# A change to a kernel

A Trainium2 kernel in raw Bass. Each change is traced through the code before it is run; then its result is given, and at the end why.

## The inputs

From the reference program:

~~~python
kernel_name = 'mk_decoder_postln_d1_seqx_r8_96b1c9'
~~~

The reference program's inputs, by name, type and shape:

~~~text
x: float32 [8, 128, 512]
ctx_1024: float32 [8, 128, 128]
mask_SxS2_ff0: float32 [128, 128]
L0_attn_attn_qkvw: float32 [512, 1536]
L0_attn_attn_qkvb: float32 [1536]
L0_attn_attn_ow: float32 [512, 512]
L0_attn_attn_ob: float32 [512]
L0_ffn_weight: float32 [512, 512]
L0_ffn_bias: float32 [512]
L0_ffn_gate_w: float32 [8, 512]
L0_ffn_in_channel_scale: float32 [8, 512]
L0_ffn_out_channel_scale: float32 [8, 512]
~~~

## The kernel

This version passes the check below. Parts that the changes do not touch are left out, as marked.

~~~python
from contextlib import ExitStack
import concourse.bass as bass
from concourse import mybir
F32 = mybir.dt.float32
F32R = mybir.dt.float32r
BF16 = mybir.dt.bfloat16
ALU = mybir.AluOpType
ACT = mybir.ActivationFunctionType
AX = mybir.AxisListType
P = 128
B = 8
GB = 2
NG = B // GB
TOK = GB * P
H = 512
KT = H // P
HEADS = 32
HD = H // HEADS
KVH = 8
HT = P // HD
E = 8
NPART = 3
# ... lines 23 to 121 stand in the diff
        def sb(name, shape, dt):
            return es.enter_context(nc.sbuf_tensor(name, shape, dt))
        def sem(name):
            return es.enter_context(nc.semaphore(name))
# ... lines 126 to 140 left out
        idf = sb("idf", [P, P], F32)
# ... lines 142 to 147 left out
        xb = sb("xb", [P, GB, H], F32)
        xH = sb("xH", [P, KT, TOK], F32R)
        xL = sb("xL", [P, KT, TOK], F32R)
# ... lines 151 to 153 left out
        kp = sb("kp", [P, NPART, KT, TOK], BF16)
        wide_a = sb("wide_a", [P, 2, H], F32)
        va = sb("va", [P, GB, HEADS, VW], F32)
        pa = sb("pa", [P, NP, H], F32)
        nma = sb("nma", [P, GB, HEADS], F32)
# ... lines 159 to 172 stand in the diff
        wide_b = sb("wide_b", [P, 2, H], F32)
        vx = sb("vx", [P, GB, KVH, VW], F32)
        pb = sb("pb", [P, NP, H], F32)
        nmb = sb("nmb", [P, GB, HEADS], F32)
        npb = sb("npb", [P, GB, NPART, HEADS], BF16)
        nrb = sb("nrb", [P, 2, HEADS], F32)
        mrb = sb("mrb", [NPART * HEADS, GB, P], BF16)
# ... lines 180 to 187 stand in the diff
        sl = sb("sl", [P, GB], F32)
        rl = sb("rl", [P, GB], F32)
        rt = sb("rt", [P, GB, E], F32)
        rtH = sb("rtH", [P, GB, E], F32R)
# ... lines 192 to 194 left out
        def at(name, shape, dt, host, skip=0):
            return nc.alloc_sbuf_tensor_at(name, shape, dt, offset=nc.lookup_mloc(host).addr + skip)
        KB = 1024
        wraw = at("wraw", [P, KT, QBLK], F32, qs)
        oraw = at("oraw", [P, KT, H], F32, qx)
        fraw = at("fraw", [P, KT, H], F32, qx, 8 * KB)
# ... lines 201 to 224 stand in the diff
            return bank_b[rb.bank(*name)]
        ld_small, ld_mask, ld_ow, ld_fw, ld_cs = (sem(n) for n in ("ld_small", "ld_mask", "ld_ow", "ld_fw", "ld_cs"))
        ld_w = [sem(f"ld_w{k}") for k in range(3)]
        ld_vb, ld_ob, ld_fb = sem("ld_vb"), sem("ld_ob"), sem("ld_fb")
        idents, w_high, w_low = sem("idents"), sem("w_high"), sem("w_low")
        ow_high, ow_low, signs, masks = sem("ow_high"), sem("ow_low"), sem("signs"), sem("masks")
        scale_step, scales, ones_a, ones_b, picks = sem("scale_step"), sem("scales"), sem("ones_a"), sem("ones_b"), sem("picks")
# ... lines 232 to 237 left out
        ln_a, rstd_step_a, rstd_a, x1_made = sem("ln_a"), sem("rstd_step_a"), sem("rstd_a"), sem("x1_made")
        c_loaded, c_permuted, vx_made = sem("c_loaded"), sem("c_permuted"), sem("vx_made")
        bias_permuted = sem("bias_permuted")
        b_first, b_second, b_third = sem("b_first"), sem("b_second"), sem("b_third")
        c_first, c_second, c_third = sem("c_first"), sem("c_second"), sem("c_third")
        x_stored, c_stored, x_stacked, c_stacked = sem("x_stored"), sem("c_stored"), sem("x_stacked"), sem("c_stacked")
        max_split_b, max_parts_b, max_stacked_b = sem("max_split_b"), sem("max_parts_b"), sem("max_stacked_b")
        pv_b, recip_b = sem("pv_b"), sem("recip_b")
# ... lines 246 to 252 stand in the diff
            return ap.rearrange("p (m h d) -> p m h d", m=KT, d=HD)
        def tile_permuted(ap):
            return ap.rearrange("p (m d h) -> p m h d", m=KT, d=HD)
        def tokens(b):
            return slice(b * P, (b + 1) * P)
# ... lines 258 to 264 left out
        def _(sp):
            def load_x(i):
                sp.dma_start(x_in[:], x[GB * i:GB * (i + 1)].rearrange("b p f -> p b f")).then_inc(x_loaded, 16)
            def load_c(i):
                sp.dma_start(c_in[:], ctx_1024[GB * i:GB * (i + 1)].rearrange("b p f -> p b f")).then_inc(c_loaded, 16)
            def stack(dst, scratch, lows_first, done):
                n = 2 if lows_first else 0
                for row, first, last in ((0, 0, NPART), (3, n // 2, n // 2 + 2), (5, n, n + 1)):
                    src = scratch[first * HD:last * HD]
                    sp.dma_start(dst[row * HD:(row + last - first) * HD], src).then_inc(done, 16)
            load_x(0)
            wv = qkvw.rearrange("(kt p) n -> p kt n", p=P)
            sp.dma_start(wraw[:, :, 0:H], wv[:, :, 0:H]).then_inc(ld_w[0], 16)
            sp.dma_start(braw[:], qkvb[0:2 * H].rearrange("(t p) -> t p", p=P)).then_inc(ld_small, 16)
            sp.dma_start(graw[:], gate_w).then_inc(ld_small, 16)
            sp.dma_start(wraw[:, :, H:2 * H], wv[:, :, H:2 * H]).then_inc(ld_w[1], 16)
            sp.dma_start(wraw[:, :, 2 * H:3 * H], wv[:, :, 2 * H:3 * H]).then_inc(ld_w[2], 16)
# ... lines 282 to 299 stand in the diff
                        sp.wait_ge(a_third, 4 * i + 2)
                        sp.dma_start(scr_q[i].rearrange("(c d) h f -> (d h) c f", d=HD),
                                     qp[:].rearrange("p c m t -> p c (m t)")).then_inc(q_stored, 16)
                        sp.wait_ge(q_stored, 16 * (i + 1))
                        stack(qs[:].rearrange("r h m t -> r h (m t)"), scr_q[i], True, q_stacked)
                    elif thread == "A" and step == ["q", 3]:
                        sp.wait_ge(a_third, 4 * i + 4)
                        sp.dma_start(scr_k[i].rearrange("(c d) h f -> (d h) c f", d=HD),
# ... lines 308 to 329 stand in the diff
                        sp.dma_start(ks[SR:SM].rearrange("r h m t -> r (h m) t"),
                                     one_row[:].rearrange("r (o t) -> r o t", o=1).broadcast_to([NPART, HT * KT, TOK])).then_inc(rows_a, 16)
# ... lines 332 to 338 stand in the diff
            sp.wait_ge(out_stored, 16 * B)
        @block.gpsimd
        def _(pool):
            n = 0
            pool.memset(idf[:], 0.0).then_inc(ident_step, 1)
# ... lines 344 to 357 left out
            def split_max(i, b, ring, nm, np_, nr, steps_done, parts_done):
                base = 3 * (GB * i + b)
# ... lines 360 to 365 left out
                pool.wait_ge(steps_done, base + 3)
                pool.tensor_tensor(np_[:, b, 2, :], nr[:, 0, :], np_[:, b, 1, :], ALU.subtract).then_inc(parts_done, 1)
            def rstd(n, mv, rs, stats, step_done, done):
                pool.wait_ge(stats, 3 * n + 3)
                pool.tensor_scalar(rs[:, 0:1], mv[:, 1:2], EPS, None, ALU.add).then_inc(step_done, 1)
# ... lines 371 to 385 stand in the diff
                        j = step[1]
                        part, slot = (qp[:, 0], j) if j < 2 else (kp[:, 2], j - 2)
                        pool.wait_ge(a_second, 4 * i + j + 1)
                        mid = (qp if j < 2 else kp)[:, 1, 2 * slot:2 * slot + 2, :]
                        pool.tensor_tensor(part[:, 2 * slot:2 * slot + 2, :], wide_a[:, j % 2].rearrange("p (m t) -> p m t", m=2),
                                           mid, ALU.subtract).then_inc(a_third, 1)
# ... lines 392 to 405 stand in the diff
                        pool.wait_ge(c_second, ib + 1)
                        pool.tensor_tensor(cp[:, 2, :], rc[:], cp[:, 1, :], ALU.subtract).then_inc(c_third, 1)
# ... lines 408 to 410 left out
                        for b in range(GB):
                            pool.tensor_copy(vx[:, b, :, 0:HD], c_in[:, b, :].rearrange("p (g d) -> p g d", d=HD)).then_inc(vx_made, 1)
# ... lines 413 to 419 stand in the diff
                            pool.wait_ge(ld_fb, 16)
                        for b in range(GB):
                            pool.tensor_tensor(x2[:, b, :], x2[:, b, :], fbias[:], ALU.add).then_inc(x2_biased, 1)
                    elif thread == "B" and name == "is":
                        u = step[1]
                        pool.wait_ge(zh_made, 2 * ib + u + 1)
# ... lines 426 to 432 stand in the diff
                            pool.tensor_tensor(owL[:, kt, :], oraw[:, kt, :], owH[:, kt, :].bitcast(F32), ALU.subtract).then_inc(ow_low, 1)
        @block.scalar
        def _(act):
# ... lines 436 to 439 left out
            for k in range(4):
                act.dma_start(icr[k * E:(k + 1) * E], in_cs).then_inc(ld_cs, 16)
                act.dma_start(ocr[k * E:(k + 1) * E], out_cs).then_inc(ld_cs, 16)
            for blk in range(3):
                act.wait_ge(ld_w[blk], 16)
# ... lines 445 to 452 stand in the diff
                        ra.wait_full(act, i, *step)
                        act.activation(xH[:, 2 * u:2 * u + 2, :], pa_bank(*step)[:].rearrange("p (m t) -> p m t", m=2), ACT.Copy).then_inc(xh_made, 1)
                    elif thread == "A" and name == "q":
# ... lines 456 to 467 stand in the diff
                        last.then_inc(a_first, 1)
                    elif name == "st":
                        b, j = step[1:]
                        k, ring, bank, pr, pv, scale = ((i, ra, pa_bank, pa, pv_a, HD ** -0.5) if thread == "A"
# ... lines 472 to 479 left out
                    elif name == "pv" and step[2] % 4 == 3:
                        b, u = step[1], step[2] // 4
                        k, ring, bank, wide, pv = (i, ra, pa_bank, wide_a, pv_a) if thread == "A" else (ib, rb, pb_bank, wide_b, pv_b)
# ... lines 483 to 532 left out
        def _(dve):
            for blk in range(3):
                for kt in range(KT):
                    dve.wait_ge(w_high, KT * blk + kt + 1)
                    low, raw = w_views(wL, wraw, kt, blk)
                    high = wH[:, kt, blk * H:(blk + 1) * H].bitcast(F32)
# ... lines 539 to 554 stand in the diff
                        dve.wait_ge(xh_made, 2 * i + u + 1)
                        dve.tensor_tensor(xL[:, 2 * u:2 * u + 2, :], pa_bank(*step)[:].rearrange("p (m t) -> p m t", m=2),
                                          xH[:, 2 * u:2 * u + 2, :].bitcast(F32), ALU.subtract).then_inc(*ra.is_empty(*step))
                    elif thread == "A" and name == "q":
                        j = step[1]
                        parts, slot, hi = (qp, j, 2) if j < 2 else (kp, j - 2, 0)
# ... lines 561 to 563 left out
                        for m in range(2):
                            last = dve.scalar_tensor_tensor(wide_a[:, j % 2, m * TOK:(m + 1) * TOK], pa_bank(*step)[:, m * TOK:(m + 1) * TOK],
                                                            bqk[:, 2 * j + m:2 * j + m + 1], parts[:, hi, 2 * slot + m, :], ALU.add, ALU.subtract)
                        last.then_inc(*ra.is_empty(*step))
                        ra.wait_emptied(dve, i, *step)
                        dve.tensor_copy(parts[:, 1, 2 * slot:2 * slot + 2, :], wide_a[:, j % 2].rearrange("p (m t) -> p m t", m=2)).then_inc(a_second, 1)
# ... lines 570 to 576 stand in the diff
                                          pa_bank(*step)[:].rearrange("p (m h d) -> p m h d", m=KT, d=HD),
                                          vbias[:].rearrange("p (m h d) -> p m h d", m=KT, d=HD), ALU.add).then_inc(*ra.is_empty(*step))
# ... lines 579 to 583 left out
                    elif name == "mt":
                        b = step[1]
                        k, ring, bank, mr = (i, ra, pa_bank, mra) if thread == "A" else (ib, rb, pb_bank, mrb)
# ... lines 587 to 601 left out
                    elif thread == "A" and name == "op":
# ... lines 603 to 605 left out
                        dve.wait_ge(xb_made, n + 1)
                        dve.tensor_tensor(tile_permuted(x1[:, b, :]), by_head(pa_bank(*step)[:]), by_head(xb[:, b, :]), ALU.add).then_inc(*ra.is_empty(*step))
# ... lines 608 to 616 stand in the diff
                        v = wide_b[:, u].rearrange("p (m t) -> p m t", m=2)
                        dve.scalar_tensor_tensor(wide_b[:, u], pb_bank(*step)[:], HD ** -0.5, kp[:, 2, 2 * u:2 * u + 2, :].rearrange("p m t -> p (m t)"),
                                                 ALU.mult, ALU.subtract).then_inc(*rb.is_empty(*step))
                        rb.wait_emptied(dve, ib, *step)
                        dve.tensor_copy(kp[:, 1, 2 * u:2 * u + 2, :], v).then_inc(b_second, 1)
# ... lines 622 to 626 left out
                    elif thread == "B" and name == "s":
                        b, g = step[1:]
                        rb.wait_full(dve, ib, *step)
                        if g >= 2:
# ... lines 631 to 636 stand in the diff
                                                            ALU.add, ALU.min, nmb[:, b, col:col + 1])
                        last.then_inc(*rb.is_empty(*step))
                    elif thread == "B" and name == "ot":
# ... lines 640 to 648 left out
                        dve.tensor_tensor(x2[:, b, :].rearrange("p (u c r d) -> p u r c d", u=2, c=4, d=HD)[:, u], v[:, :, :, 0:HD],
                                          rd.broadcast_to([P, 4, 4, HD]), ALU.mult).then_inc(*rb.is_empty(*step))
                        if u == 1:
# ... lines 652 to 658 stand in the diff
                                          negate=True).then_inc(top_made, 1)
                    elif thread == "B" and name == "rr":
                        rb.wait_emptied(dve, ib, "rt")
# ... lines 662 to 679 left out
                    elif thread == "B" and name == "ff":
# ... lines 681 to 683 left out
                        rb.wait_emptied(dve, ib, "os", b)
                        dve.tensor_tensor(wide_b[:, b], pb_bank(*step)[:], osb[:], ALU.mult).then_inc(*rb.is_empty(*step))
# ... lines 686 to 692 stand in the diff
                        rb.wait_full(dve, 0, "small")
                        dve.tensor_copy(bqk[:], pb_bank("small")[:, 0:2 * KT])
                        dve.tensor_copy(gT[:], pb_bank("small")[:, P:P + KT * E].rearrange("p (k e) -> p k e", e=E)).then_inc(*rb.is_empty("small"))
                    elif thread == "C" and name == "mask":
# ... lines 697 to 720 left out
        def _(pe):
# ... lines 722 to 726 left out
            def project(dst, lefts, rights):
                for kt in range(KT):
                    (lh, ll), (rh, rl_) = lefts(kt), rights(kt)
                    pe.matmul(dst, lh, rh, start=kt == 0, stop=False)
                    pe.matmul(dst, lh, rl_, start=False, stop=False)
# ... lines 732 to 750 stand in the diff
                                kt = 2 * u + m
                                last = pe.transpose(dst[:, m * TOK + b * P:m * TOK + (b + 1) * P], x_in[:, b, kt * P:(kt + 1) * P], idf[:])
                        last.then_inc(*ra.is_full(*step))
                    elif thread == "A" and name == "q":
                        j = step[1]
# ... lines 756 to 762 stand in the diff
                            last = project(dst[:, m * TOK:(m + 1) * TOK],
                                           lambda kt: (wH[:, kt, col:col + P], wL[:, kt, col:col + P]),
                                           lambda kt: (xH[:, kt, :], xL[:, kt, :]))
# ... lines 766 to 772 stand in the diff
                    elif thread == "A" and name == "s":
# ... lines 774 to 777 left out
                        for m in range(KT):
                            last = pe.matmul(dst[:, m * P:(m + 1) * P], qs[0:SR, j, m, tokens(b)], ks[0:SR, j, m, tokens(b)], start=True, stop=True)
                        last.then_inc(*ra.is_full(*step))
# ... lines 781 to 787 stand in the diff
                    elif thread == "A" and name == "st":
# ... lines 789 to 795 stand in the diff
                        last.then_inc(*ra.is_full(*step))
                    elif thread == "A" and name == "pv":
# ... lines 798 to 816 left out
                    elif thread == "A" and name == "ct":
                        b = step[1]
                        ra.wait_emptied(pe, i, "ot", b, 0)
                        ra.wait_emptied(pe, i, "ot", b, 1)
                        for kt in range(KT):
                            last = pe.transpose(dst[:, kt * P:(kt + 1) * P], cx[:, kt * P:(kt + 1) * P], idf[:])
                        last.then_inc(*ra.is_full(*step))
# ... lines 824 to 840 stand in the diff
                        for b in range(GB):
                            last = pe.transpose(dst[:, tokens(b)], c_perm[:, b, :], idf[:])
# ... lines 843 to 853 stand in the diff
                        b, g = step[1:]
# ... lines 855 to 859 left out
                        d4 = dst[:].rearrange("p (r t) -> p r t", r=4)
# ... lines 861 to 867 stand in the diff
                        if g % 4 == 0:
                            rb.wait_free(pe, ib, "pv", b, g // 4)
                        dst = pb_bank("pv", b, g // 4)
                        rb.wait_emptied(pe, ib, "st", b, g)
# ... lines 872 to 937 left out
def kernel(**inputs):
# ... lines 939 to 944 left out
    for name in _INS:
        a = _np.ascontiguousarray(inputs[name])
        arrays[f"in_{name}_dram"] = a
        args.append(nc.dram_tensor(f"in_{name}_dram", a.shape, _mybir.dt.from_np(a.dtype), kind="ExternalInput").ap())
    args.append(nc.dram_tensor("out_0_dram", (B, P, H), F32, kind="ExternalOutput").ap())
    for name, heads, cols in (("scr_q", HT, KT * TOK), ("scr_k", HT, KT * TOK), ("scr_x", HT, KT * TOK), ("scr_c", KVH, TOK)):
        args.append(nc.dram_tensor(name, (NG, NPART * HD, heads, cols), BF16, kind="Internal").ap())
# ... lines 952 to 954 left out
~~~

## The check

Each version is built for the chip and then run in the instruction-level simulator with its race detector on. The run must end, and the outputs must be finite and agree with the reference within bounds. A version can fail by a data race, a semaphore race, a deadlock, NaN or inf, wrong values, a read of memory that it has not written, or a refusal by the build. The simulator fills memory that was never written with NaN and refuses most reads of bytes that still belong to an earlier tile.

## Change 1, to the kernel above

~~~diff
--- before.py
+++ after.py
@@ -23,99 +23,142 @@
 SR = 6 * HD
 SM = SR + NPART
 VW = 32
-NP = 4
+NP = 2
 EPS = 1e-5
 LOWEST = -3.0e38
 QBLK = 3 * H
 class Ring:
-    def __init__(self, full, empty, order, before=()):
+    def __init__(self, thread, full, empty, turns):
         self.full, self.empty = full, empty
-        self.unit = {}
-        uses, turn = [0] * 4, 0
-        placed = []
-        for name in before:
-            self.unit[name] = (turn % 3, uses[turn % 3], 0)
-            uses[turn % 3] += 1
-            turn += 1
-        turn = 0
-        for name in order:
-            k = 3 if name[0] == "pv" else turn % 3
-            turn += k < 3
-            placed.append((name, k))
-        per = [sum(1 for _, k in placed if k == n) for n in range(4)]
-        for name, k in placed:
-            self.unit[name] = (k, uses[k], per[k])
-            uses[k] += 1
+        self.slot = {}
+        self.count = {}
+        uses = [0] * 4
+        for t, steps in turns:
+            for th, lag, *name in steps:
+                if th == thread and name[0] in NOT_IN_RING or th != thread and (th != "C" or thread != "B"):
+                    continue
+                if th == "C" and name[0] not in ("small", "swt"):
+                    continue
+                if name[0] == "pv":
+                    if name[2] % 4:
+                        continue
+                    name = ["pv", name[1], name[2] // 4]
+                unit = tuple(name)
+                if unit not in self.slot:
+                    self.slot[unit] = (3, lag)
+                    if unit[0] != "pv":
+                        place = full_order(thread).index(unit) if th != "C" else ORDER_C.index(unit)
+                        self.slot[unit] = (place % 3, lag)
+                k = self.slot[unit][0]
+                self.count[unit, t] = uses[k]
+                uses[k] += 1
+    def before(self, i, unit):
+        lag = self.slot[unit][1]
+        if isinstance(i, int):
+            return self.count[unit, i + lag]
+        base, per = self.count[unit, 1], self.count[unit, 2] - self.count[unit, 1]
+        return i * per + (base + (lag - 1) * per)
     def bank(self, *name):
-        return self.unit[name][0]
+        return self.slot[name][0]
     def wait_full(self, eng, i, *name):
-        k, n, per = self.unit[name]
-        eng.wait_ge(self.full[k], i * per + n + 1)
+        eng.wait_ge(self.full[self.bank(*name)], self.before(i, name) + 1)
     def wait_emptied(self, eng, i, *name):
-        k, n, per = self.unit[name]
-        eng.wait_ge(self.empty[k], i * per + n + 1)
+        eng.wait_ge(self.empty[self.bank(*name)], self.before(i, name) + 1)
     def wait_free(self, eng, i, *name):
-        k, n, per = self.unit[name]
-        if not isinstance(i, int) or i * per + n > 0:
-            eng.wait_ge(self.empty[k], i * per + n)
+        n = self.before(i, name)
+        if not isinstance(n, int) or n > 0:
+            eng.wait_ge(self.empty[self.bank(*name)], n)
     def is_full(self, *name):
-        return self.full[self.unit[name][0]], 1
+        return self.full[self.bank(*name)], 1
     def is_empty(self, *name):
-        return self.empty[self.unit[name][0]], 1
-def schedule(a=True, b=True):
-    s = [("B", "xt", 0), ("B", "xt", 1), ("B", "ctx"), ("A", "xt", 0), ("A", "xt", 1)]
-    s += [("A", "q", 0), ("A", "q", 1), ("A", "q", 2)]
-    s += [("B", "s", 0, g) for g in range(4)] + [("A", "q", 3)]
-    s += [("B", "s", 0, g) for g in range(4, 8)] + [("A", "v", 0)]
-    s += [("B", "s", 1, g) for g in range(4)] + [("A", "v", 1)]
-    s += [("B", "s", 1, g) for g in range(4, 8)] + [("B", "mt", 0)]
+        return self.empty[self.bank(*name)], 1
+NOT_IN_RING = ("xb", "lc", "n1", "n2", "n3")
+ORDER_C = [("small",)] + [("swt", k) for k in range(4)]
+def schedule():
+    s = []
+    def a(name, *idx, lag=0):
+        s.append(("A", lag, name, *idx))
+    def b(name, *idx):
+        s.append(("B", 1, name, *idx))
+    a("xt", 0); a("xt", 1)
+    a("ct", 1, lag=1)
+    a("q", 0)
+    b("xt", 0); b("ctx")
+    a("op", 1, lag=1)
+    a("q", 1)
+    a("n1", 1, lag=1)
+    a("v", 0)
+    b("xt", 1)
+    a("xb")
+    a("q", 2)
+    a("q", 3)
+    for g in range(8):
+        b("s", 0, g)
+        if g == 3:
+            a("v", 1)
+    a("lc")
+    for g in range(8):
+        b("s", 1, g)
+        if g == 3:
+            b("mt", 0)
     beside = {
-        (0, 3): [("B", "mt", 1)],
-        (1, 1): [("B", "ot", 0, 0)], (1, 2): [("B", "ot", 0, 1)], (1, 3): [("A", "mt", 0)],
+        (0, 1): lambda: b("mt", 1),
+        (1, 1): lambda: b("ot", 0, 0), (1, 2): lambda: b("ot", 0, 1), (1, 3): lambda: a("mt", 0), (1, 4): lambda: b("n2", 0),
+    }
+    for j in range(3):
+        a("s", 0, j)
+    for q in range(GB):
+        for j in range(HT):
+            n = q * HT + j + 3
+            if n < 16:
+                a("s", n // 8, n % 8)
+            b("st", q, j)
+            if j >= 1:
+                b("pv", q, j - 1)
+            if (q, j) in beside:
+                beside[q, j]()
+        b("pv", q, HT - 1)
+    beside = {
+        (0, 0): [("B", "ot", 1, 0)], (0, 1): [("B", "ot", 1, 1)], (0, 2): [("A", "mt", 1)],
+        (0, 3): [("B", "n2", 1)],
+        (0, 5): [("B", "cx", 0)], (0, 6): [("B", "cx", 1)], (0, 7): [("B", "rl")],
+        (1, 0): [("A", "ot", 0, 0)], (1, 1): [("A", "ot", 0, 1), ("B", "rt")],
+        (1, 3): [("A", "ct", 0)], (1, 4): [("B", "rr")],
+        (1, 5): [("A", "op", 0)], (1, 6): [("B", "is", 0)], (1, 7): [("B", "is", 1)],
     }
     for q in range(GB):
         for j in range(HT):
-            s += [("A", "s", q, j), ("B", "st", q, j)]
+            a("st", q, j)
             if j >= 1:
-                s.append(("B", "pv", q, j - 1))
-            s += beside.get((q, j), [])
-        s.append(("B", "pv", q, HT - 1))
-    beside = {
-        (0, 0): [("B", "ot", 1, 0)], (0, 1): [("B", "ot", 1, 1)], (0, 3): [("A", "mt", 1)],
-        (0, 5): [("B", "cx", 0)], (0, 6): [("B", "cx", 1)], (0, 7): [("B", "rl")],
-        (1, 0): [("A", "ot", 0, 0)], (1, 1): [("A", "ot", 0, 1)], (1, 2): [("B", "rt")],
-        (1, 4): [("A", "ct", 0), ("B", "rr")], (1, 5): [("B", "is", 0)], (1, 6): [("B", "is", 1)],
-        (1, 7): [("A", "op", 0)],
-    }
-    for q in range(GB):
-        for j in range(HT):
-            s.append(("A", "st", q, j))
-            if j >= 1:
-                s.append(("A", "pv", q, j - 1))
-            s += beside.get((q, j), [])
-        s.append(("A", "pv", q, HT - 1))
-    s += [("B", "os", 0), ("B", "ff", 0), ("A", "ot", 1, 0), ("A", "ot", 1, 1)]
-    s += [("B", "os", 1), ("B", "ff", 1), ("A", "ct", 1), ("A", "op", 1)]
-    return [x for x in s if (x[0] == "A" and a) or (x[0] == "B" and b)]
+                a("pv", q, j - 1)
+            for th, *name in beside.get((q, j), []):
+                (a if th == "A" else b)(*name)
+        a("pv", q, HT - 1)
+    a("n1", 0)
+    b("os", 0)
+    b("ff", 0)
+    a("ot", 1, 0)
+    a("ot", 1, 1)
+    b("os", 1)
+    b("ff", 1)
+    b("n3", 0)
+    b("n3", 1)
+    return s
 def first_turn():
-    s = schedule(b=False)
-    at = s.index(("A", "q", 2))
-    s[at:at] = [("C", "mask"), ("C", "ow")]
-    at = s.index(("A", "s", 0, 0))
-    s[at:at] = [("C", "sign")]
-    at = s.index(("A", "s", 1, 0))
-    s[at:at] = [("C", "swt", 0), ("C", "swt", 1)]
-    at = s.index(("A", "st", 0, 0))
-    s[at:at] = [("C", "swt", 2), ("C", "swt", 3), ("C", "scales")]
-    return [("C", "small")] + s
-def units(steps, thread):
-    out = []
-    for t, *name in steps:
-        if t == thread and name[0] != "pv":
-            out.append(tuple(name))
-        elif t == thread and name[2] % 4 == 0:
-            out.append(("pv", name[1], name[2] // 4))
-    return out
+    s = [x for x in schedule() if x[1] == 0]
+    def insert(at, steps):
+        k = s.index(at)
+        s[k:k] = [("C", 0, *x) for x in steps]
+    insert(("A", 0, "q", 0), [("small",)])
+    insert(("A", 0, "q", 2), [("mask",), ("ow",)])
+    insert(("A", 0, "s", 0, 0), [("sign",)])
+    insert(("A", 0, "s", 1, 0), [("swt", 0), ("swt", 1)])
+    insert(("A", 0, "st", 0, 0), [("swt", 2), ("swt", 3), ("scales",)])
+    return s
+def all_turns():
+    return [(0, first_turn())] + [(t, schedule()) for t in range(1, NG)] + [(NG, [x for x in schedule() if x[1] == 1])]
+def full_order(thread):
+    return [tuple(x[2:]) for x in schedule() if x[0] == thread and x[2] not in NOT_IN_RING + ("pv",)]
 def decoder_layer(nc, x, ctx_1024, mask, qkvw, qkvb, ow, ob, fw, fb, gate_w, in_cs, out_cs, out, scr_q, scr_k, scr_x, scr_c):
     es = ExitStack()
     with es:
@@ -159,14 +202,17 @@
         npa = sb("npa", [P, GB, NPART, HEADS], BF16)
         nra = sb("nra", [P, 2, HEADS], F32)
         mra = sb("mra", [NPART * HEADS, GB, P], BF16)
+        cx = sb("cx", [P, H], F32)
+        cH = sb("cH", [P, KT, P], F32R)
+        cL = sb("cL", [P, KT, P], F32R)
         rda = sb("rda", [P, HEADS], F32)
         x1 = sb("x1", [P, GB, H], F32)
         sta = sb("sta", [P, 6], F32)
-        mva = sb("mva", [P, 2], F32)
-        rsa = sb("rsa", [P, 2], F32)
+        mva = sb("mva", [P, GB, 2], F32)
+        rsa = sb("rsa", [P, GB, 2], F32)
         c_in = sb("c_in", [P, GB, P], F32)
         c_perm = sb("c_perm", [P, GB, P], F32)
-        qx = sb("qx", [P, HT, KT, TOK], BF16)
+        qx = sb("qx", [P, GB, HT, KT, P], BF16)
         kx = sb("kx", [P, KVH, TOK], BF16)
         cp = sb("cp", [P, NPART, TOK], BF16)
         rc = sb("rc", [P, TOK], F32)
@@ -180,8 +226,8 @@
         rdb = sb("rdb", [P, HEADS], F32)
         x2 = sb("x2", [P, GB, H], F32)
         stb = sb("stb", [P, 6], F32)
-        mvb = sb("mvb", [P, 2], F32)
-        rsb = sb("rsb", [P, 2], F32)
+        mvb = sb("mvb", [P, GB, 2], F32)
+        rsb = sb("rsb", [P, GB, 2], F32)
         lg = sb("lg", [E, TOK], F32)
         nl = sb("nl", [P, GB], F32)
         el = sb("el", [P, GB, E], F32)
@@ -201,24 +247,20 @@
         sgn = at("sgn", [P, KT, H], BF16, kx)
         icr = at("icr", [4 * E, H], F32, pb)
         ocr = at("ocr", [4 * E, H], F32, pb, 2 * KB)
-        cshi = at("cshi", [4 * E, H], F32R, pb, 4 * KB)
-        cslo = at("cslo", [4 * E, H], F32, pb, 6 * KB)
+        cshi = at("cshi", [4 * E, H], F32R, wide_b)
+        cslo = at("cslo", [4 * E, H], F32, wide_b, 2 * KB)
         graw = at("graw", [E, H], F32, x2)
         braw = at("braw", [2 * KT, P], F32, x2, 2 * KB)
         bperm = at("bperm", [2 * KT, P], F32, x2, 3 * KB)
-        cx = at("cx", [P, H], F32, xH)
-        cH = at("cH", [P, KT, P], F32R, xH, 2 * KB)
-        cL = at("cL", [P, KT, P], F32R, xL)
         x2T = at("x2T", [P, KT, TOK], F32, qx)
         zf = at("zf", [P, KT, TOK], F32, qx, 4 * KB)
         zH = at("zH", [P, KT, TOK], F32R, qx, 8 * KB)
         zL = at("zL", [P, KT, TOK], F32R, qx, 12 * KB)
         bank_a = [es.enter_context(nc.psum_tensor(f"bank_a{k}", [P, H], F32)) for k in range(4)]
         bank_b = [es.enter_context(nc.psum_tensor(f"bank_b{k}", [P, H], F32)) for k in range(4)]
-        ra = Ring([sem(f"full_a{k}") for k in range(4)], [sem(f"empty_a{k}") for k in range(4)],
-                  units(schedule(), "A"))
-        rb = Ring([sem(f"full_b{k}") for k in range(4)], [sem(f"empty_b{k}") for k in range(4)],
-                  units(schedule(), "B"), [("small",)] + [("swt", k) for k in range(4)])
+        turns = all_turns()
+        ra = Ring("A", [sem(f"full_a{k}") for k in range(4)], [sem(f"empty_a{k}") for k in range(4)], turns)
+        rb = Ring("B", [sem(f"full_b{k}") for k in range(4)], [sem(f"empty_b{k}") for k in range(4)], turns)
         def pa_bank(*name):
             return bank_a[ra.bank(*name)]
         def pb_bank(*name):
@@ -246,7 +288,6 @@
         ln_b, rstd_step_b, rstd_b, x2_made, x2_biased = sem("ln_b"), sem("rstd_step_b"), sem("rstd_b"), sem("x2_made"), sem("x2_biased")
         top_made, exp_made, route_step, route_made = sem("top_made"), sem("exp_made"), sem("route_step"), sem("route_made")
         zh_made, zl_made, y_made, out_stored = sem("zh_made"), sem("zl_made"), sem("y_made"), sem("out_stored")
-        turns = [(0, first_turn())] + [(i, schedule()) for i in range(1, NG)] + [(NG, schedule(a=False))]
         def permuted(ap):
             return ap.rearrange("p (h d) -> p d h", d=HD)
         def by_head(ap):
@@ -282,18 +323,22 @@
             sp.dma_start(oraw[:], ow.rearrange("(kt p) n -> p kt n", p=P)).then_inc(ld_ow, 16)
             sp.dma_start(fraw[:], fw.rearrange("(ot p) n -> p ot n", p=P)).then_inc(ld_fw, 16)
             for t, steps in turns:
-                i, ib = t, t - 1
-                for thread, *step in steps:
+                for thread, lag, *step in steps:
+                    i = ib = t - lag
                     name = step[0]
-                    if thread == "B" and step == ["xt", 1]:
-                        sp.wait_ge(b_third, 2 * (ib + 1))
-                        sp.dma_start(scr_x[ib].rearrange("(c d) h f -> (d h) c f", d=HD),
-                                     kp[:].rearrange("p c m t -> p c (m t)")).then_inc(x_stored, 16)
+                    if thread == "B" and name == "xt":
+                        b = step[1]
+                        sp.wait_ge(b_third, GB * ib + b + 1)
+                        part = slice(b * H, (b + 1) * H)
+                        sp.dma_start(scr_x[ib].rearrange("(c d) h f -> (d h) c f", d=HD)[:, :, part],
+                                     kp[:].rearrange("p c m t -> p c (m t)")[:, :, part]).then_inc(x_stored, 16)
+                        sp.wait_ge(x_stored, 16 * (GB * ib + b + 1))
+                        if ib > 0:
+                            rb.wait_full(sp, ib - 1, "ff", 1)
+                        stack(qx[:, b].rearrange("r h m t -> r h (m t)"), scr_x[ib][:, :, part], True, x_stacked)
                     elif thread == "B" and name == "ctx":
                         sp.wait_ge(c_third, ib + 1)
                         sp.dma_start(scr_c[ib].rearrange("(c d) h f -> (d h) c f", d=HD), cp[:]).then_inc(c_stored, 16)
-                        sp.wait_ge(x_stored, 16 * (ib + 1))
-                        stack(qx[:].rearrange("r h m t -> r h (m t)"), scr_x[ib], True, x_stacked)
                         sp.wait_ge(c_stored, 16 * (ib + 1))
                         stack(kx[:], scr_c[ib], False, c_stacked)
                     elif thread == "A" and step == ["q", 1]:
@@ -308,22 +353,24 @@
                                      kp[:].rearrange("p c m t -> p c (m t)")).then_inc(k_stored, 16)
                         sp.wait_ge(k_stored, 16 * (i + 1))
                         stack(ks[:].rearrange("r h m t -> r h (m t)"), scr_k[i], False, k_stacked)
-                    elif thread == "A" and step == ["v", 1]:
-                        if t < NG - 1:
+                    elif thread == "A" and name == "xb":
+                        if i < NG - 1:
                             ra.wait_full(sp, i, "xt", 1)
                             sp.wait_ge(xb_made, GB * (i + 1))
                             load_x(i + 1)
-                        if t > 0:
-                            rb.wait_full(sp, ib, "ctx")
-                            sp.wait_ge(vx_made, GB * (ib + 1))
-                        load_c(i)
                     elif name == "mt":
                         b = step[1]
                         k, src, dst, done, ring = (i, mra, qs, max_stacked_a, ra) if thread == "A" else (ib, mrb, qx, max_stacked_b, rb)
                         ring.wait_emptied(sp, k, "mt", b)
                         for c in range(NPART):
-                            sp.dma_start(dst[SR + c:SR + c + 1, :, :, tokens(b)].rearrange("r h m t -> r (h m) t"),
+                            row = dst[SR + c:SR + c + 1, :, :, tokens(b)] if thread == "A" else dst[SR + c:SR + c + 1, b]
+                            sp.dma_start(row.rearrange("r h m t -> r (h m) t"),
                                          src[c * HEADS:(c + 1) * HEADS, b, :]).then_inc(done, 16)
+                    elif thread == "A" and name == "lc":
+                        if i > 0:
+                            rb.wait_full(sp, i - 1, "ctx")
+                            sp.wait_ge(vx_made, GB * i)
+                        load_c(i)
                     elif thread == "C" and name == "ow":
                         sp.wait_ge(ones_row, 1)
                         sp.wait_ge(w_low, 3 * KT)
@@ -332,7 +379,7 @@
                     elif thread == "C" and step == ["swt", 3]:
                         rb.wait_full(sp, 0, "swt", 3)
                         sp.dma_start(kx[SR:SM], one_row[:].rearrange("r (o t) -> r o t", o=1).broadcast_to([NPART, KVH, TOK])).then_inc(rows_b, 16)
-                    elif thread == "B" and name == "ff":
+                    elif thread == "B" and name == "n3":
                         b = step[1]
                         sp.wait_ge(y_made, GB * ib + b + 1)
                         sp.dma_start(out[GB * ib + b], x2[:, b, :]).then_inc(out_stored, 16)
@@ -371,15 +418,15 @@
                 pool.wait_ge(step_done, n + 1)
                 pool.tensor_tensor(rs[:, 1:2], rs[:, 0:1], half[:, 0:1], ALU.pow).then_inc(done, 1)
             for t, steps in turns:
-                i, ib = t, t - 1
-                for thread, *step in steps:
+                for thread, lag, *step in steps:
+                    i = ib = t - lag
                     name = step[0]
-                    if thread == "A" and step == ["xt", 0]:
+                    if thread == "A" and name == "xb":
                         pool.wait_ge(x_loaded, 16 * (i + 1))
-                        if t == 0:
+                        if i == 0:
                             pool.wait_ge(ld_ob, 16)
                         else:
-                            pool.wait_ge(x1_made, GB * i)
+                            ra.wait_emptied(pool, i - 1, "op", 1)
                         for b in range(GB):
                             pool.tensor_tensor(xb[:, b, :], x_in[:, b, :], obias[:], ALU.add).then_inc(xb_made, 1)
                     elif thread == "A" and name == "q":
@@ -392,14 +439,14 @@
                     elif thread == "A" and name == "mt":
                         split_max(i, step[1], ra, nma, npa, nra, max_split_a, max_parts_a)
                     elif thread == "A" and name == "op":
-                        rstd(GB * i + step[1], mva, rsa, ln_a, rstd_step_a, rstd_a)
+                        rstd(GB * i + step[1], mva[:, step[1]], rsa[:, step[1]], ln_a, rstd_step_a, rstd_a)
                     elif thread == "B" and name == "xt":
                         u = step[1]
                         if u == 0:
                             pool.wait_ge(c_loaded, 16 * (ib + 1))
                             for b in range(GB):
                                 pool.tensor_copy(c_perm[:, b, :].rearrange("p (d g) -> p d g", d=HD), permuted(c_in[:, b, :])).then_inc(c_permuted, 1)
-                        pool.wait_ge(b_second, 2 * ib + u + 1)
+                        pool.wait_ge(b_second, GB * ib + u + 1)
                         pool.tensor_tensor(kp[:, 0, 2 * u:2 * u + 2, :], wide_b[:, u].rearrange("p (m t) -> p m t", m=2),
                                            kp[:, 1, 2 * u:2 * u + 2, :], ALU.subtract).then_inc(b_third, 1)
                     elif thread == "B" and name == "ctx":
@@ -413,7 +460,7 @@
                     elif thread == "B" and name == "mt":
                         split_max(ib, step[1], rb, nmb, npb, nrb, max_split_b, max_parts_b)
                     elif thread == "B" and name == "ot" and step[2] == 1:
-                        rstd(2 * GB * ib + step[1], mvb, rsb, ln_b, rstd_step_b, rstd_b)
+                        rstd(2 * GB * ib + step[1], mvb[:, step[1]], rsb[:, step[1]], ln_b, rstd_step_b, rstd_b)
                     elif thread == "B" and step == ["cx", 1]:
                         rb.wait_full(pool, ib, "cx", 1)
                         if ib == 0:
@@ -426,7 +473,7 @@
                         pool.tensor_tensor(zL[:, 2 * u:2 * u + 2, :], zf[:, 2 * u:2 * u + 2, :],
                                            zH[:, 2 * u:2 * u + 2, :].bitcast(F32), ALU.subtract).then_inc(zl_made, 1)
                     elif thread == "B" and name == "ff":
-                        rstd(2 * GB * ib + GB + step[1], mvb, rsb, ln_b, rstd_step_b, rstd_b)
+                        rstd(2 * GB * ib + GB + step[1], mvb[:, step[1]], rsb[:, step[1]], ln_b, rstd_step_b, rstd_b)
                     elif thread == "C" and name == "ow":
                         pool.wait_ge(ow_high, KT)
                         for kt in range(KT):
@@ -445,8 +492,8 @@
                 for kt in range(KT):
                     act.activation(*w_views(wH, wraw, kt, blk), ACT.Copy).then_inc(w_high, 1)
             for t, steps in turns:
-                i, ib = t, t - 1
-                for thread, *step in steps:
+                for thread, lag, *step in steps:
+                    i = ib = t - lag
                     name = step[0]
                     if thread == "A" and name == "xt":
                         u = step[1]
@@ -456,12 +503,12 @@
                         j = step[1]
                         dst, slot, stored = (qp[:, 2], j, q_stored) if j < 2 else (kp[:, 0], j - 2, k_stored)
                         ra.wait_full(act, i, *step)
-                        if t == 0 and j == 0:
+                        if i == 0 and j == 0:
                             rb.wait_emptied(act, 0, "small")
-                        if t > 0:
+                        if i > 0:
                             act.wait_ge(stored, 16 * i)
                             if j >= 2:
-                                act.wait_ge(x_stored, 16 * i)
+                                act.wait_ge(x_stored, 16 * GB * i)
                         for m in range(2):
                             last = act.activation(dst[:, 2 * slot + m, :], pa_bank(*step)[:, m * TOK:(m + 1) * TOK], ACT.Identity,
                                                   bias=bqk[:, 2 * j + m:2 * j + m + 1])
@@ -539,16 +586,17 @@
                     if blk < 2:
                         high = high.rearrange("p (m d h) -> p m d h", m=KT, d=HD)
                     dve.tensor_tensor(low, raw, high, ALU.subtract).then_inc(w_low, 1)
-            def normalise(n, v, st, mv, rs, stats, rstd_done, done):
-                dve.wait_ge(stats, 3 * n + 1)
-                dve.bn_stats(st[:], v).then_inc(stats, 1)
-                dve.wait_ge(stats, 3 * n + 2)
-                dve.bn_aggr(mv[:], st[:]).then_inc(stats, 1)
-                dve.wait_ge(rstd_done, n + 1)
-                dve.tensor_scalar(v, v, mv[:, 0:1], rs[:, 1:2], ALU.subtract, ALU.mult).then_inc(done, 1)
+            def deviations(n, v, b):
+                dve.wait_ge(ln_b, 3 * n + 1)
+                dve.bn_stats(stb[:], v).then_inc(ln_b, 1)
+                dve.wait_ge(ln_b, 3 * n + 2)
+                dve.bn_aggr(mvb[:, b], stb[:]).then_inc(ln_b, 1)
+            def normalise(n, v, b, done):
+                dve.wait_ge(rstd_b, n + 1)
+                dve.tensor_scalar(v, v, mvb[:, b, 0:1], rsb[:, b, 1:2], ALU.subtract, ALU.mult).then_inc(done, 1)
             for t, steps in turns:
-                i, ib = t, t - 1
-                for thread, *step in steps:
+                for thread, lag, *step in steps:
+                    i = ib = t - lag
                     name = step[0]
                     if thread == "A" and name == "xt":
                         u = step[1]
@@ -570,7 +618,7 @@
                     elif thread == "A" and name == "v":
                         b = step[1]
                         ra.wait_full(dve, i, *step)
-                        if t == 0 and b == 0:
+                        if i == 0 and b == 0:
                             dve.wait_ge(ld_vb, 16)
                             dve.wait_ge(ones_a, 1)
                         dve.tensor_tensor(va[:, b].rearrange("p (h m) w -> p m h w", m=KT)[:, :, :, 0:HD],
@@ -608,9 +656,11 @@
                         ra.wait_emptied(dve, i, *step)
                         dve.bn_stats(sta[:], x1[:, b, :]).then_inc(ln_a, 1)
                         dve.wait_ge(ln_a, 3 * n + 1)
-                        dve.bn_aggr(mva[:], sta[:]).then_inc(ln_a, 2)
-                        dve.wait_ge(rstd_a, n + 1)
-                        dve.tensor_scalar(x1[:, b, :], x1[:, b, :], mva[:, 0:1], rsa[:, 1:2], ALU.subtract, ALU.mult).then_inc(x1_made, 1)
+                        dve.bn_aggr(mva[:, b], sta[:]).then_inc(ln_a, 2)
+                    elif thread == "A" and name == "n1":
+                        b = step[1]
+                        dve.wait_ge(rstd_a, GB * i + b + 1)
+                        dve.tensor_scalar(x1[:, b, :], x1[:, b, :], mva[:, b, 0:1], rsa[:, b, 1:2], ALU.subtract, ALU.mult).then_inc(x1_made, 1)
                     elif thread == "B" and name == "xt":
                         u = step[1]
                         dve.wait_ge(b_first, 2 * ib + u + 1)
@@ -631,6 +681,8 @@
                             rb.wait_emptied(dve, ib, "s", b, g - 2)
                         elif b == 1:
                             rb.wait_emptied(dve, ib, "s", 0, g + 6)
+                        elif g == 0:
+                            dve.wait_ge(b_third, GB * (ib + 1))
                         for r in range(4):
                             col = (4 * (g % 2) + r) * KT + g // 2
                             last = dve.tensor_tensor_reduce(wide_b[:, g % 2, r * P:(r + 1) * P], pb_bank(*step)[:, r * P:(r + 1) * P], mraw[:], -1.0, -LOWEST,
@@ -652,7 +704,9 @@
                             rb.wait_emptied(dve, ib, "ot", b, 0)
                             rb.wait_emptied(dve, ib, "ot", b, 1)
                             dve.tensor_tensor(by_head(x2[:, b, :]), by_head(x2[:, b, :]), tile_permuted(x1[:, b, :]), ALU.add).then_inc(ln_b, 1)
-                            normalise(n, x2[:, b, :], stb, mvb, rsb, ln_b, rstd_b, x2_made)
+                            deviations(n, x2[:, b, :], b)
+                    elif thread == "B" and name == "n2":
+                        normalise(2 * GB * ib + step[1], x2[:, step[1], :], step[1], x2_made)
                     elif thread == "B" and name == "rt":
                         rb.wait_full(dve, ib, *step)
                         dve.tensor_reduce(nl[:], pb_bank(*step)[:, 0:GB * E].rearrange("p (b e) -> p b e", e=E), AX.X, ALU.max,
@@ -686,7 +740,9 @@
                         rb.wait_emptied(dve, ib, *step)
                         dve.wait_ge(x2_biased, GB * ib + b + 1)
                         dve.tensor_tensor(x2[:, b, :], wide_b[:, b], x2[:, b, :], ALU.add).then_inc(ln_b, 1)
-                        normalise(n, x2[:, b, :], stb, mvb, rsb, ln_b, rstd_b, y_made)
+                        deviations(n, x2[:, b, :], b)
+                    elif thread == "B" and name == "n3":
+                        normalise(2 * GB * ib + GB + step[1], x2[:, step[1], :], step[1], y_made)
                     elif thread == "C" and name == "small":
                         dve.wait_ge(ld_small, 32)
                         dve.tensor_copy(bperm[:].rearrange("p (d h) -> p d h", d=HD), permuted(braw[:])).then_inc(bias_permuted, 1)
@@ -732,19 +788,19 @@
                     last = pe.matmul(dst, ll, rh, start=False, stop=kt == KT - 1)
                 return last
             for t, steps in turns:
-                i, ib = t, t - 1
-                for thread, *step in steps:
+                for thread, lag, *step in steps:
+                    i = ib = t - lag
                     name = step[0]
-                    if thread == "A" and name != "pv":
+                    if thread == "A" and name not in NOT_IN_RING + ("pv",):
                         ra.wait_free(pe, i, *step)
                         dst = pa_bank(*step)
-                    elif thread == "B" and name != "pv":
+                    elif thread == "B" and name not in NOT_IN_RING + ("pv",):
                         rb.wait_free(pe, ib, *step)
                         dst = pb_bank(*step)
                     if thread == "A" and name == "xt":
                         u = step[1]
                         pe.wait_ge(x_loaded, 16 * (i + 1))
-                        if t == 0 and u == 0:
+                        if i == 0 and u == 0:
                             pe.wait_ge(idents, 1)
                         for m in range(2):
                             for b in range(GB):
@@ -756,7 +812,7 @@
                         if j == 0:
                             ra.wait_emptied(pe, i, "xt", 0)
                             ra.wait_emptied(pe, i, "xt", 1)
-                        if t == 0 and j % 2 == 0:
+                        if i == 0 and j % 2 == 0:
                             pe.wait_ge(w_low, KT * (j // 2 + 1))
                         for m in range(2):
                             col = (2 * j + m) * P
@@ -766,7 +822,7 @@
                         last.then_inc(*ra.is_full(*step))
                     elif thread == "A" and name == "v":
                         b = step[1]
-                        if t == 0 and b == 0:
+                        if i == 0 and b == 0:
                             pe.wait_ge(w_low, 3 * KT)
                         project(dst[:], lambda kt: (xH[:, kt, tokens(b)], xL[:, kt, tokens(b)]),
                                 lambda kt: (wH[:, kt, 2 * H:3 * H], wL[:, kt, 2 * H:3 * H])).then_inc(*ra.is_full(*step))
@@ -781,7 +837,7 @@
                     elif name == "mt":
                         b = step[1]
                         k, ring, parts, done = (i, ra, npa, max_parts_a) if thread == "A" else (ib, rb, npb, max_parts_b)
-                        if t <= 1:
+                        if i == 0:
                             pe.wait_ge(idents, 2)
                         pe.wait_ge(done, GB * k + b + 1)
                         pe.transpose(dst[0:NPART * HEADS, 0:P // 2].bitcast(BF16), parts[:, b].rearrange("p c h -> p (c h)"), idb[:]).then_inc(*ring.is_full(*step))
@@ -789,7 +845,7 @@
                         b, j = step[1:]
                         if j == 0:
                             pe.wait_ge(max_stacked_a, 48 * (GB * i + b + 1))
-                            if t == 0:
+                            if i == 0:
                                 pe.wait_ge(rows_a, 16)
                         for m in range(KT):
                             last = pe.matmul(dst[:, m * P:(m + 1) * P], ks[0:SM, j, m, tokens(b)], qs[0:SM, j, m, tokens(b)], start=True, stop=True)
@@ -824,17 +880,15 @@
                     elif thread == "A" and name == "op":
                         b = step[1]
                         ra.wait_emptied(pe, i, "ct", b)
-                        if t == 0 and b == 0:
+                        if i == 0 and b == 0:
                             pe.wait_ge(ow_low, KT)
                         project(dst[:], lambda kt: (cH[:, kt, :], cL[:, kt, :]),
                                 lambda kt: (owH[:, kt, :], owL[:, kt, :])).then_inc(*ra.is_full(*step))
                     elif thread == "B" and name == "xt":
-                        u = step[1]
-                        pe.wait_ge(x1_made, GB * (ib + 1))
-                        for m in range(2):
-                            for b in range(GB):
-                                kt = 2 * u + m
-                                last = pe.transpose(dst[:, m * TOK + b * P:m * TOK + (b + 1) * P], x1[:, b, kt * P:(kt + 1) * P], idf[:])
+                        b = step[1]
+                        pe.wait_ge(x1_made, GB * ib + b + 1)
+                        for kt in range(KT):
+                            last = pe.transpose(dst[:, kt * P:(kt + 1) * P], x1[:, b, kt * P:(kt + 1) * P], idf[:])
                         last.then_inc(*rb.is_full(*step))
                     elif thread == "B" and name == "ctx":
                         pe.wait_ge(c_permuted, GB * (ib + 1))
@@ -843,11 +897,12 @@
                         last.then_inc(*rb.is_full(*step))
                     elif thread == "B" and name == "s":
                         b, g = step[1:]
+                        if g == 0:
+                            pe.wait_ge(x_stacked, 48 * (GB * ib + b + 1))
                         if b == 0 and g == 0:
-                            pe.wait_ge(x_stacked, 48 * (ib + 1))
                             pe.wait_ge(c_stacked, 48 * (ib + 1))
                         for r in range(4):
-                            last = pe.matmul(dst[:, r * P:(r + 1) * P], qx[0:SR, 4 * (g % 2) + r, g // 2, tokens(b)], kx[0:SR, g, tokens(b)],
+                            last = pe.matmul(dst[:, r * P:(r + 1) * P], qx[0:SR, b, 4 * (g % 2) + r, g // 2, :], kx[0:SR, g, tokens(b)],
                                              start=True, stop=True)
                         last.then_inc(*rb.is_full(*step))
                     elif thread == "B" and name == "st":
@@ -861,7 +916,7 @@
                         pe.matmul(d4, mH[:], idr[:], start=True, stop=False)
                         pe.matmul(d4, mL[:], idr[:], start=False, stop=False)
                         a = 4 * (g % 2)
-                        pe.matmul(d4, kx[0:SM, g, tokens(b)], qx[0:SM, a:a + 4, g // 2, tokens(b)], start=False, stop=True).then_inc(*rb.is_full(*step))
+                        pe.matmul(d4, kx[0:SM, g, tokens(b)], qx[0:SM, b, a:a + 4, g // 2, :], start=False, stop=True).then_inc(*rb.is_full(*step))
                     elif thread == "B" and name == "pv":
                         b, g = step[1:]
                         n = (GB * ib + b) * KVH + g
~~~

### Trace

1. The hunks, in order.
- Constants and `Ring`: `NP` goes from 4 to 2, and counts come from a walk over all turns with a lag per step. Touches the `full_*`/`empty_*` waits and the banks 0..3 of each thread.
- `schedule`, `first_turn`: a new order. `ct 1` and `op 1` run one turn late, with new steps `xb`, `lc`, `n1`, `n2`, `n3`.
- Buffers: `cx`, `cH`, `cL` stand alone. `mva`, `rsa`, `mvb`, `rsb` gain a GB axis. `qx` becomes `[P, GB, HT, KT, P]`. `cshi`, `cslo` move into `wide_b`.
- SP: B `xt` stores and stacks each token block by itself (`x_stored`, `x_stacked`). `load_x`, `load_c` and the output store move.
- Pool: `xb` moves, and rstd uses per-block slices.
- ACT: `x_stored` threshold becomes `16 * GB * i`.
- DVE: normalise is split, and B `s` gains a `b_third` wait.
- PE: B `xt` is per block, with a new `x_stacked` threshold and new `qx` indices.

2. Ring counts. `count[unit, t]` is taken in walk order, which is PE's issue order, and `before` reads `count[unit, i + lag]`. In turn 0, B holds only `small`, `swt 0..3`, on banks 0,1,2,0,1. At turn 1, B `xt 0` has place 0, bank 0, count 2, so PE waits `empty_b[0] >= 2`, after `small` and `swt 2`. For `op 1` of group 0, lag 1, the count is that of turn 1, where it is issued. A bank is refilled only after `wait_free`, so each empty count has one meaning. Sound.

3. Do the sizes agree? `pb` is `[P, 2, H]` F32 = 4096 bytes; `icr` takes 0..2047 and `ocr` 2048..4095. `cshi` and `cslo` fill the 4096 bytes of `wide_b`. `qx` is 2·8·4·128·2 = 16384 bytes, and `x2T`, `zf`, `zH`, `zL` fill it at 4 KiB each. DVE first writes `wide_b` for B after its own `dve.wait_ge(scales, k + 1)`, which stands behind its last reads of `cshi` and `cslo`. The `pa`/`pb` slot waits that use `NP` lie in left-out lines.

4. `x1` chain. DVE `op b` adds +1 and +2 to `ln_a`, so 3 per n, and Pool waits `3 * n + 3`. `n1` waits `rstd_a >= GB * i + b + 1`. Order: `op 0`, `n1 0`, then in the next turn `op 1`, `n1 1`. `sta` is thus rewritten only after a `rstd_a` wait that implies the earlier `bn_aggr`. PE B `xt b` waits `x1_made >= GB * ib + b + 1`; `n1 1` stands before B `xt 1` in the schedule, so that wait points backward.

5. B layer norm. Per n: the add, `bn_stats`, `bn_aggr`, three increments of `ln_b`. `ff 0` and `ff 1` both use `stb` before any `n3`; does the second `bn_stats` overwrite early? `dve.wait_ge(ln_b, 3 * n + 1)` with n = 3 needs 10, and nine come from n = 0..2, including the last `bn_aggr`. Closed. `n2 0` at (1,4) follows `ot 0 1` at (1,2) and precedes `ot 1 1`; `mvb[:, 0]` is rewritten only at `ff 0`.

6. `xb` and the loads. Pool waits `ra.wait_emptied(pool, i - 1, "op", 1)`, a step earlier in the same turn, so the last reader of `xb` has finished. SP `load_x(i + 1)` waits both readers of `x_in`: `xt 1` full and `xb_made`. `load_c(i)` waits `ctx` full of group i-1 and `vx_made >= GB * i`. No forward wait appears.

7. `cx`, `cH`, `cL`. `ct 1` of group i now follows `xt` of group i+1, which the old alias on `xH` would not allow; separate buffers remove the clash. PE's program order puts `ct 1` after `op 0`, so a full `ct 1` bank means `op 0` has read `cH`. The filling lines are left out.

8. B `xt` layout. PE writes column `kt*128 + tok` of block b; `kp[:, c, 2b:2b+2, :]` flat is b·512 + kt·128 + tok, and `part = slice(b * H, (b + 1) * H)` picks exactly that. `qx[:, b]` flattens to 512 columns per head. The reads `qx[0:SR, b, 4 * (g % 2) + r, g // 2, :]` match. Values agree when the data has landed.

9. Does `x_stacked` show which block has landed? `stack` issues three DMAs, each `.then_inc(done, 16)`, so 48 per block. PE waits at `s 0 0`:
`pe.wait_ge(x_stacked, 48 * (GB * ib + b + 1))`, which is 48 for ib = 0, b = 0, and at `s 1 0` it is 96.
The schedule puts both B `xt 0` and B `xt 1` before B `s 0 0`. The question is whether block 1's three DMAs can be in flight while block 0's are unfinished.
SP between the two stacks: `ctx` waits `c_third` and `c_stored`; `q 1` waits `a_third` and `q_stored`; then `xt 1` waits `b_third >= 2` and `x_stored >= 32`, and issues. None of these waits on `x_stacked`.

10. Is there an indirect order? `b_third >= 2` comes from Pool, fed by `b_second`, DVE, ACT, and PE's `xt 1` transposes. PE issues those before its first `x_stacked` wait, so PE does not hold them back for block 0. The `rb.wait_full(sp, ib - 1, "ff", 1)` concerns the previous group and is absent at ib = 0. The `x_stored >= 32` wait covers the stores to `scr_x`, not the stacks.
Sharing the SP queue does not help: the Trainium skill's page on DMA says completion is not FIFO per issuing engine, and that with two DMAs in flight on one semaphore a wait can pass on the later one's early increments. So 48 can be reached as 40 from block 0 and 8 from block 1, and PE reads `qx[0:SR, 0, ...]` with a part unlanded.

11. Is this shape new? Formerly one stack per group was waited at `48 * (ib + 1)`, and the next group's stack came after PE had passed that wait. `max_stacked_a` and `max_stacked_b` also give 48 per block, but there SP's second batch needs `mt 1`: PE issues A's at (0,2) and B's at (0,1), each after the `st 0 0` wait for the first batch. That order exists for them and is missing for `x_stacked`. At group 1 the threshold is 144 with 96 guaranteed, and the same mix is possible.

12. Remaining places. `x_stored` is waited by SP after each store, so its increments cannot mix, and ACT's `16 * GB * i` is a full total. The B `mt` row DMA into `dst[SR + c:SR + c + 1, b]` has shape `[1, HT, KT, P]`, matching 32·128 elements. B `s 0 0` waits `b_third >= GB * (ib + 1)` before DVE rewrites `wide_b`.

13. Weighing. Ring counts, layer-norm splits and layouts close. The one open place is `x_stacked`: two unordered groups of DMA increments on one semaphore with an intermediate threshold. It is present on the first B group, and a detector of ordering should report it whatever the timing. The resulting early read of `qx` is the same fault seen as data; the wait itself is met first. The forecast is a semaphore race, with some doubt over how strictly same-queue DMA increments are judged.

Verdict before the run: it fails with a semaphore race (chance of passing: 27 in 100).

### Result

The version passed the check.

## Why change 1 passed

A near version deadlocked:

~~~text
DeadlockException: Deadlock detected!
simulate(): machine quiescent with 44 timeline(s) still parked — deadlock:
  core 0 I-123: parked on SemWait { wait: SyncWait { sync_type: semaphore, id: 169, ant_name: Some("b_third"), wait_mode: sem_ge_imm, wait_value: Some(2), wait_reg: None }, receive_overhead_ns: 0 }
  core 0 I-1579: parked on SemWait { wait: SyncWait { sync_type: semaphore, id: 146, ant_name: Some("a_first"), wait_mode: sem_ge_imm, wait_value: Some(7), wait_reg: None }, receive_overhead_ns: 11 }
[cut]
~~~

From that version to this one:

~~~diff
--- before.py
+++ after.py
@@ -88,12 +88,13 @@
     a("q", 1)
     a("n1", 1, lag=1)
-    a("q", 2)
+    a("v", 0)
     b("xt", 1)
     a("xb")
+    a("q", 2)
     a("q", 3)
     for g in range(8):
         b("s", 0, g)
         if g == 3:
-            a("v", 0)
+            a("v", 1)
     a("lc")
     for g in range(8):
@@ -101,5 +102,4 @@
         if g == 3:
             b("mt", 0)
-            a("v", 1)
     beside = {
         (0, 1): lambda: b("mt", 1),
~~~

The tightest place is `kp`, which thread A's `q 2`/`q 3` and thread B's `xt` share. Before ACT overwrites `kp[:, 0]` for group i it runs `act.wait_ge(x_stored, 16 * GB * i)`: 32 at i = 1, so the stores of both B `xt` blocks of group 0 must be done. Each engine runs its steps in schedule order, so both `xt` steps must stand before `q 2`. Here they do: `b("xt", 1)`, `a("xb")`, `a("q", 2)`. Only `a("v", 0)`, which leaves `kp` alone, fills the gap.

The near version had `a("q", 2)` ahead of `b("xt", 1)`. ACT then needs 32, but only `xt 0` can give its 16. SP's second store waits `b_third >= 2`, and DVE and Pool cannot supply that: DVE stands earlier, at `q 2`, waiting for ACT. The message fits: `b_third` 2 is `GB * ib + b + 1` at ib = 0, b = 1 (likely SP), and `a_first` 7 is 4·1 + 2 + 1, `q 2` of group 1 (likely DVE). ACT's own park is likely in the cut part. The deciding rule comes from the code: a wait must not need a step that stands later in the waiter's own order and that itself needs the waiter.

At t = 0 the wait is skipped; t = 1..3 need 32, 64 and 96, each from stores that stand earlier in the order.

On a chip. No chip run of this version is shown, and a pass in the simulator leaves that open.

The trace in hindsight. Step 10 went wrong. Step 9 says truly of SP's waits, "None of these waits on `x_stacked`", but step 10 then concluded that none of them orders the stacks, `x_stored` included. It left out part of the DMA page it cited: a semaphore increment lands only after every earlier write of that SDMA engine. Before block 1's stack, SP waits for `c_stored` and `x_stored >= 16 * (GB * ib + b + 1)`. Those stores were issued after block 0's stack and span 128 partitions, so by the page's rule k = 16. All 16 increments therefore imply that block 0's stack increments have landed. The page's counterexample is a later k = 1 DMA. Steps 11 and 13 fall with this: group 1 has the same guard, and the stack semaphore is not mixed. How the detector orders these DMAs is not printed.

Step 12 took `16 * GB * i` as a full total without asking whether `xt 1` precedes `q 2`. No step visited that ordering, which is the real risk.

To carry over. When steps of two threads that share a buffer are reordered, check that no wait needs an increment from a step that stands later in the waiting engine's list and that itself needs that engine. Before calling shared DMA increments mixed, check whether a completed later DMA on all 16 engines of the same queue separates them.
